# Epsilon folded into the Sqrt activation of the shared rsqrt helper, and the Wq low-half split moved to GpSimd

A Trainium2 kernel in raw Bass, reviewed for correctness before it was run.

## The reference

~~~python
import numpy as np
import jax
import jax.numpy as jnp
def _softmax(x, axis=-1):
    return jax.nn.softmax(x, axis=axis)
def _gelu(x):
    return jax.nn.gelu(x, approximate=True)
def _silu(x):
    return jax.nn.silu(x)
def _sigmoid(x):
    return jax.nn.sigmoid(x)
def _layernorm(x, axis=-1, eps=1e-05):
    m = jnp.mean(x, axis=axis, keepdims=True)
    v = jnp.var(x, axis=axis, keepdims=True)
    return (x - m) / jnp.sqrt(v + eps)
def _scatter_add(tgt, idx, src, axis=0):
    return tgt.at[idx].add(src)
def _segment_sum(src, seg, n):
    return jax.ops.segment_sum(src, seg, n)
kernel_name = 'mk_xattn_ffn_d2_seqx_r4_efc2e9'
def setup_inputs(seed: int=0):
    np.random.seed(seed)
    _w = jnp.asarray
    def _rec_inputs():
        import jax
        import jax.numpy as jnp
        _rk = jax.random.key(seed)
        x = -0.000125 + 0.9999 * jax.random.normal(jax.random.fold_in(_rk, 1), (2, 512, 1024), jnp.float32)
        _lenS = 512 - jax.random.randint(jax.random.fold_in(_rk, 7), (2,), 0, max(1, 512 // 4) + 1, jnp.int32)
        _lenS2 = 1024 - jax.random.randint(jax.random.fold_in(_rk, 8), (2,), 0, max(1, 1024 // 4) + 1, jnp.int32)
        _ctx_4096P = jax.random.normal(jax.random.fold_in(_rk, 11), (2, 16, 1024), jnp.float32)
        _ctx_4096c = jax.random.dirichlet(jax.random.fold_in(_rk, 511), 0.3 * jnp.ones((16,), jnp.float32), (2, 1024))
        _ctx_4096t = jnp.einsum('bsk,bkd->bsd', _ctx_4096c, _ctx_4096P)
        _ctx_4096t = _ctx_4096t * jax.lax.rsqrt(jnp.mean(jnp.square(_ctx_4096t)) + 1e-12) * 0.953939
        ctx_4096 = -5.72187e-05 + 0.999849 * (_ctx_4096t + 0.3 * jax.random.normal(jax.random.fold_in(_rk, 611), (2, 1024, 1024), jnp.float32))
        return (x, ctx_4096)
    x, ctx_4096 = _rec_inputs()
    def _L0_xattn_setup():
        import jax, jax.numpy as jnp
        import numpy as np
        QMIN = 0.0
        QMAX = 255.0
        def fake_quant(x, scale, zp):
            s = scale.reshape(())
            z = zp.reshape(())
            q = jnp.clip(jnp.round(x / s + z), QMIN, QMAX)
            return (q - z) * s
        key = jax.random.key(seed)
        k1, k2 = jax.random.split(key)
        B, M, K, N = (4, 512, 1024, 1024)
        x1 = jax.random.normal(k1, (B, M, K), dtype=jnp.float32)
        x2 = jax.random.normal(k2, (B, K, N), dtype=jnp.float32)
        x1_scale = jnp.full((1,), 8.0 / 255.0, dtype=jnp.float32)
        x1_zp = jnp.full((1,), 128.0, dtype=jnp.float32)
        x2_scale = jnp.full((1,), 8.0 / 255.0, dtype=jnp.float32)
        x2_zp = jnp.full((1,), 128.0, dtype=jnp.float32)
        return {'x1': x1, 'x2': x2, 'x1_scale': x1_scale, 'x1_zp': x1_zp, 'x2_scale': x2_scale, 'x2_zp': x2_zp}
    _L0_xattn_all = _L0_xattn_setup()
    _L0_xattn_in = {k: v for k, v in _L0_xattn_all.items() if k in ('x1_scale', 'x1_zp', 'x2_scale', 'x2_zp')}
    del _L0_xattn_all
    def _L0_ffn_setup():
        import jax, jax.numpy as jnp
        import numpy as np
        N_STREAMS = 4
        DIM = 256
        SINKHORN_ITERS = 50
        SINKHORN_TAU = 0.1
        RMS_EPS = 1.1920929e-07
        def sinkhorn_log(logits, num_iters=SINKHORN_ITERS, tau=SINKHORN_TAU):
            Z = logits / tau
            u0 = jnp.zeros(Z.shape[:-1], Z.dtype)
            v0 = jnp.zeros_like(u0)
            def step(carry, _):
                u, v = carry
                u = -jax.nn.logsumexp(Z + v[..., None, :], axis=-1)
                v = -jax.nn.logsumexp(Z + u[..., :, None], axis=-2)
                return ((u, v), None)
            (u, v), _ = jax.lax.scan(step, (u0, v0), None, length=num_iters)
            return jnp.exp(Z + u[..., :, None] + v[..., None, :])
        key = jax.random.key(seed)
        ks = jax.random.split(key, 6)
        B, T = (4, 512)
        n, C = (N_STREAMS, DIM)
        wd = n * C
        x = jax.random.normal(ks[0], (B, T, wd), dtype=jnp.float32)
        W_res = 0.01 * jax.random.normal(ks[1], (n * n, wd), dtype=jnp.float32)
        W_pre = 0.01 * jax.random.normal(ks[2], (n, wd), dtype=jnp.float32)
        W_post = 0.01 * jax.random.normal(ks[3], (n, wd), dtype=jnp.float32)
        H_res_base = jnp.full((n, n), -0.5, dtype=jnp.float32)
        H_res_base = H_res_base.at[jnp.arange(n), jnp.arange(n)].set(0.0)
        H_pre_base = jnp.zeros((n,), dtype=jnp.float32).at[0].set(1.0)
        H_post_base = jnp.zeros((n,), dtype=jnp.float32)
        gate = jnp.array([5.0], dtype=jnp.float32)
        W_branch = 1.0 / np.sqrt(C) * jax.random.normal(ks[4], (C, C), dtype=jnp.float32)
        return {'x': x, 'W_res': W_res, 'W_pre': W_pre, 'W_post': W_post, 'H_res_base': H_res_base, 'H_pre_base': H_pre_base, 'H_post_base': H_post_base, 'gate': gate, 'W_branch': W_branch}
    _L0_ffn_all = _L0_ffn_setup()
    _L0_ffn_in = {k: v for k, v in _L0_ffn_all.items() if k in ('W_res', 'W_pre', 'W_post', 'H_res_base', 'H_pre_base', 'H_post_base', 'gate', 'W_branch')}
    del _L0_ffn_all
    def _L1_xattn_setup():
        import jax, jax.numpy as jnp
        import numpy as np
        TEXT_DIM = 1024
        FEATURE_DIM = 1024
        def _xavier_uniform(key, shape):
            fan_in, fan_out = (shape[1], shape[0])
            limit = float(np.sqrt(6.0 / (fan_in + fan_out)))
            return jax.random.uniform(key, shape, jnp.float32, -limit, limit)
        key = jax.random.key(seed)
        k1, k2, k3, k4 = jax.random.split(key, 4)
        text = jax.random.normal(k1, (8, 512, TEXT_DIM), jnp.float32)
        features = jax.random.normal(k2, (8, 144, FEATURE_DIM), jnp.float32)
        Wq = _xavier_uniform(k3, (FEATURE_DIM, TEXT_DIM))
        bq = jnp.zeros((FEATURE_DIM,), jnp.float32)
        Wk = _xavier_uniform(k4, (FEATURE_DIM, FEATURE_DIM))
        bk = jnp.zeros((FEATURE_DIM,), jnp.float32)
        return {'text': text, 'features': features, 'Wq': Wq, 'bq': bq, 'Wk': Wk, 'bk': bk}
    _L1_xattn_all = _L1_xattn_setup()
    _L1_xattn_in = {k: v for k, v in _L1_xattn_all.items() if k in ('Wq', 'bq', 'Wk', 'bk')}
    del _L1_xattn_all
    def _L1_ffn_setup():
        import jax, jax.numpy as jnp
        import numpy as np
        D_MODEL = 1024
        D_HIDDEN = 2752
        RANK = 16
        BATCH, SEQ = (2, 512)
        def _matmul_lora(x, w, a, b, scale=1.0):
            out = jnp.einsum('bsd,hd->bsh', x, w)
            out = out + jnp.einsum('bsr,hr->bsh', jnp.einsum('bsd,rd->bsr', x, a), b) * scale
            return out
        key = jax.random.key(seed)
        ks = jax.random.split(key, 10)
        s = 0.02
        return {'x': jax.random.normal(ks[0], (BATCH, SEQ, D_MODEL), jnp.float32), 'gate_w': jax.random.normal(ks[1], (D_HIDDEN, D_MODEL), jnp.float32) * s, 'up_w': jax.random.normal(ks[2], (D_HIDDEN, D_MODEL), jnp.float32) * s, 'down_w': jax.random.normal(ks[3], (D_MODEL, D_HIDDEN), jnp.float32) * s, 'gate_a': jax.random.normal(ks[4], (RANK, D_MODEL), jnp.float32) * s, 'gate_b': jax.random.normal(ks[5], (D_HIDDEN, RANK), jnp.float32) * s, 'up_a': jax.random.normal(ks[6], (RANK, D_MODEL), jnp.float32) * s, 'up_b': jax.random.normal(ks[7], (D_HIDDEN, RANK), jnp.float32) * s, 'down_a': jax.random.normal(ks[8], (RANK, D_HIDDEN), jnp.float32) * s, 'down_b': jax.random.normal(ks[9], (D_MODEL, RANK), jnp.float32) * s}
    _L1_ffn_all = _L1_ffn_setup()
    _L1_ffn_in = {k: v for k, v in _L1_ffn_all.items() if k in ('gate_w', 'up_w', 'down_w', 'gate_a', 'gate_b', 'up_a', 'up_b', 'down_a', 'down_b')}
    del _L1_ffn_all
    return {'x': x, 'ctx_4096': ctx_4096, 'L0_xattn_x1_scale': _L0_xattn_in['x1_scale'], 'L0_xattn_x1_zp': _L0_xattn_in['x1_zp'], 'L0_xattn_x2_scale': _L0_xattn_in['x2_scale'], 'L0_xattn_x2_zp': _L0_xattn_in['x2_zp'], 'L0_ffn_W_res': _L0_ffn_in['W_res'], 'L0_ffn_W_pre': _L0_ffn_in['W_pre'], 'L0_ffn_W_post': _L0_ffn_in['W_post'], 'L0_ffn_H_res_base': _L0_ffn_in['H_res_base'], 'L0_ffn_H_pre_base': _L0_ffn_in['H_pre_base'], 'L0_ffn_H_post_base': _L0_ffn_in['H_post_base'], 'L0_ffn_gate': _L0_ffn_in['gate'], 'L0_ffn_W_branch': _L0_ffn_in['W_branch'], 'L1_xattn_Wq': _L1_xattn_in['Wq'], 'L1_xattn_bq': _L1_xattn_in['bq'], 'L1_xattn_Wk': _L1_xattn_in['Wk'], 'L1_xattn_bk': _L1_xattn_in['bk'], 'L1_ffn_gate_w': _L1_ffn_in['gate_w'], 'L1_ffn_up_w': _L1_ffn_in['up_w'], 'L1_ffn_down_w': _L1_ffn_in['down_w'], 'L1_ffn_gate_a': _L1_ffn_in['gate_a'], 'L1_ffn_gate_b': _L1_ffn_in['gate_b'], 'L1_ffn_up_a': _L1_ffn_in['up_a'], 'L1_ffn_up_b': _L1_ffn_in['up_b'], 'L1_ffn_down_a': _L1_ffn_in['down_a'], 'L1_ffn_down_b': _L1_ffn_in['down_b']}
def reference(x, ctx_4096, L0_xattn_x1_scale, L0_xattn_x1_zp, L0_xattn_x2_scale, L0_xattn_x2_zp, L0_ffn_W_res, L0_ffn_W_pre, L0_ffn_W_post, L0_ffn_H_res_base, L0_ffn_H_pre_base, L0_ffn_H_post_base, L0_ffn_gate, L0_ffn_W_branch, L1_xattn_Wq, L1_xattn_bq, L1_xattn_Wk, L1_xattn_bk, L1_ffn_gate_w, L1_ffn_up_w, L1_ffn_down_w, L1_ffn_gate_a, L1_ffn_gate_b, L1_ffn_up_a, L1_ffn_up_b, L1_ffn_down_a, L1_ffn_down_b):
    import jax
    import jax.numpy as jnp
    def _L0_xattn_ref(x1, x2, x1_scale, x1_zp, x2_scale, x2_zp):
        import jax, jax.numpy as jnp
        import numpy as np
        QMIN = 0.0
        QMAX = 255.0
        def fake_quant(x, scale, zp):
            s = scale.reshape(())
            z = zp.reshape(())
            q = jnp.clip(jnp.round(x / s + z), QMIN, QMAX)
            return (q - z) * s
        q1 = fake_quant(x1, x1_scale, x1_zp)
        q2 = fake_quant(x2, x2_scale, x2_zp)
        return jnp.matmul(q1, q2)
    def _L0_ffn_ref(x, W_res, W_pre, W_post, H_res_base, H_pre_base, H_post_base, gate, W_branch):
        import jax, jax.numpy as jnp
        import numpy as np
        N_STREAMS = 4
        DIM = 256
        SINKHORN_ITERS = 50
        SINKHORN_TAU = 0.1
        RMS_EPS = 1.1920929e-07
        def sinkhorn_log(logits, num_iters=SINKHORN_ITERS, tau=SINKHORN_TAU):
            Z = logits / tau
            u0 = jnp.zeros(Z.shape[:-1], Z.dtype)
            v0 = jnp.zeros_like(u0)
            def step(carry, _):
                u, v = carry
                u = -jax.nn.logsumexp(Z + v[..., None, :], axis=-1)
                v = -jax.nn.logsumexp(Z + u[..., :, None], axis=-2)
                return ((u, v), None)
            (u, v), _ = jax.lax.scan(step, (u0, v0), None, length=num_iters)
            return jnp.exp(Z + u[..., :, None] + v[..., None, :])
        B, T, nC = x.shape
        n = N_STREAMS
        C = nC // n
        x_norm = x * jax.lax.rsqrt(jnp.mean(x * x, axis=-1, keepdims=True) + RMS_EPS)
        H_res_logits = (x_norm @ W_res.T).reshape(B, T, n, n) + H_res_base
        H_pre_logits = x_norm @ W_pre.T + H_pre_base
        H_post_logits = x_norm @ W_post.T + H_post_base
        H_res = sinkhorn_log(H_res_logits)
        H_pre = jax.nn.softmax(H_pre_logits, axis=-1)
        H_post = jax.nn.softmax(H_post_logits, axis=-1)
        g = jax.nn.sigmoid(gate)[0]
        I = jnp.eye(n, dtype=H_res.dtype)
        H_res = (1.0 - g) * I + g * H_res
        x_streams = x.reshape(B, T, n, C)
        x_pre = jnp.einsum('btnc,btn->btc', x_streams, H_pre)
        y = x_pre @ W_branch
        x_mixed = jnp.einsum('btij,btjc->btic', H_res, x_streams)
        y_distributed = jnp.einsum('btc,btn->btnc', y, H_post)
        return (x_mixed + y_distributed).reshape(B, T, nC)
    def _L1_xattn_ref(text, features, Wq, bq, Wk, bk):
        import jax, jax.numpy as jnp
        import numpy as np
        TEXT_DIM = 1024
        FEATURE_DIM = 1024
        def _xavier_uniform(key, shape):
            fan_in, fan_out = (shape[1], shape[0])
            limit = float(np.sqrt(6.0 / (fan_in + fan_out)))
            return jax.random.uniform(key, shape, jnp.float32, -limit, limit)
        Q = jnp.einsum('btx,dx->btd', text, Wq) + bq
        K = jnp.einsum('bpx,dx->bpd', features, Wk) + bk
        scale = 1.0 / jnp.sqrt(jnp.asarray(K.shape[-1], K.dtype))
        scores = jnp.einsum('btd,bpd->btp', Q, K) * scale
        attn = jax.nn.softmax(scores, axis=-1)
        attended = jnp.einsum('btp,bpd->btd', attn, features)
        return attended
    def _L1_ffn_ref(x, gate_w, up_w, down_w, gate_a, gate_b, up_a, up_b, down_a, down_b):
        import jax, jax.numpy as jnp
        import numpy as np
        D_MODEL = 1024
        D_HIDDEN = 2752
        RANK = 16
        BATCH, SEQ = (2, 512)
        def _matmul_lora(x, w, a, b, scale=1.0):
            out = jnp.einsum('bsd,hd->bsh', x, w)
            out = out + jnp.einsum('bsr,hr->bsh', jnp.einsum('bsd,rd->bsr', x, a), b) * scale
            return out
        gate = _matmul_lora(x, gate_w, gate_a, gate_b)
        up = _matmul_lora(x, up_w, up_a, up_b)
        hidden = jax.nn.silu(gate) * up
        out = _matmul_lora(hidden, down_w, down_a, down_b)
        return out
    x = x + _L0_xattn_ref(_layernorm(x, axis=-1), ctx_4096, L0_xattn_x1_scale, L0_xattn_x1_zp, L0_xattn_x2_scale, L0_xattn_x2_zp)
    x = x + _L0_ffn_ref(_layernorm(x, axis=-1), L0_ffn_W_res, L0_ffn_W_pre, L0_ffn_W_post, L0_ffn_H_res_base, L0_ffn_H_pre_base, L0_ffn_H_post_base, L0_ffn_gate, L0_ffn_W_branch)
    x = x + _L1_xattn_ref(_layernorm(x, axis=-1), ctx_4096, L1_xattn_Wq, L1_xattn_bq, L1_xattn_Wk, L1_xattn_bk)
    x = x + _L1_ffn_ref(_layernorm(x, axis=-1), L1_ffn_gate_w, L1_ffn_up_w, L1_ffn_down_w, L1_ffn_gate_a, L1_ffn_gate_b, L1_ffn_up_a, L1_ffn_up_b, L1_ffn_down_a, L1_ffn_down_b)
    return x
_drawn_inputs = setup_inputs
def setup_inputs(seed=0):
    import zlib
    import numpy as np
    out = dict(_drawn_inputs(seed))
    spreads = {'L0_ffn_H_post_base': (0.0, 0.8), 'L1_xattn_bq': (0.0, 2.0), 'L1_xattn_bk': (0.0, 2.0)}
    factors = {'L0_ffn_W_res': 3.972,
     'L0_ffn_W_pre': 8.0,
     'L0_ffn_W_post': 8.0,
     'L0_ffn_H_res_base': 3.188,
     'L0_ffn_H_pre_base': 8.0,
     'L0_ffn_W_branch': 8.0,
     'L1_xattn_Wq': 8.0,
     'L1_xattn_Wk': 8.0,
     'L1_ffn_gate_w': 6.952,
     'L1_ffn_up_w': 6.668,
     'L1_ffn_down_w': 6.698,
     'L1_ffn_gate_a': 8.0,
     'L1_ffn_gate_b': 8.0,
     'L1_ffn_up_a': 8.0,
     'L1_ffn_up_b': 8.0,
     'L1_ffn_down_a': 8.0,
     'L1_ffn_down_b': 8.0}
    for name, (base, spread) in spreads.items():
        noise = np.random.default_rng([zlib.crc32(name.encode()), seed]).standard_normal(out[name].shape)
        drawn = base * np.exp(spread * noise) if base else spread * noise
        out[name] = jnp.asarray(drawn.astype(out[name].dtype))
    for name, factor in factors.items():
        out[name] = (out[name] * factor).astype(out[name].dtype)
    return out
~~~

## The kernel before

This version passed the check below.

Parts that the change does not touch are left out, as marked.

~~~python
from contextlib import ExitStack
import concourse.bass as bass
from concourse import mybir
P = 128
B, S, D = 2, 512, 1024
T = B * S
POS = 1024
NT = T // P
BT = S // P
KD = D // P
KP = POS // P
NST, CST = 4, D // 4
NLOG = NST * NST + 2 * NST
SINK_ITERS, SINK_TAU = 50, 0.1
RMS_EPS, LN_EPS = 1.1920929e-07, 1e-05
HID, RANK = 2752, 16
HT = -(-HID // P)
HTAIL = HID - (HT - 1) * P
HALF = 512
QHALF = 128.0
MAGIC = 1.5 * 2.0 ** 23
WS = 64.0
HS = 1.0 / 16.0
SINK_SCALE = 2.0 ** 120
F32, F16, BF16 = mybir.dt.float32, mybir.dt.float16, mybir.dt.bfloat16
ALU, ACT, AX = mybir.AluOpType, mybir.ActivationFunctionType, mybir.AxisListType
finished = {}
class Engine:
# ... lines 29 to 31 left out
    def start(self, waits):
        return max([self.clock] + [finished[id(s), v] + 0.1 for s, v in waits])
    def do(self, ins, *waits, mark=True, work=None):
        self.items.append((waits, ins, (self.sem, 1) if mark else None))
        self.count += bool(mark)
        self.clock = self.start(waits) + self.fixed + self.rate * (self.work if work is None else work)
        finished[id(self.sem), self.count] = self.clock
        return self.sem, self.count
# ... lines 40 to 61 left out
class Ring:
    def __init__(self, bufs):
        self.free = [(buf, ()) for buf in bufs]
    def take(self):
        while not self.free:
            yield None
        return self.free.pop(0)
    def give(self, buf, *marks):
        self.free.append((buf, marks))
    def retire(self, *bufs):
        marks = []
        for buf in bufs:
            while buf not in [b for b, _ in self.free]:
                yield None
            n = [b for b, _ in self.free].index(buf)
            marks += self.free.pop(n)[1]
        return marks
def interleave(*tasks):
    ready = [[-lead, n, task, lead] for n, (task, lead) in enumerate(tasks)]
    asleep = []
    while ready:
# ... lines 83 to 85 left out
        except StopIteration:
            ready.remove(turn)
            mark = ()
        if mark is None:
            ready.remove(turn)
            asleep.append(turn)
# ... lines 92 to 99 left out
def build(nc, x, ctx, ctx_t, consts, small_w, w_branch, wq, wk, bqk, gate_w, gate_tail, up_w,
          up_tail, down_w, down_tail, gate_a, gate_bt, up_a, up_bt, down_a, down_bt, out_t):
    stack = ExitStack()
    with stack:
        def sb(name, shape, dt):
            return stack.enter_context(nc.sbuf_tensor(name, shape, dt))
        def sem(name):
            return stack.enter_context(nc.semaphore(name))
        X = sb("X", [P, NT, D], F32)
        XT = sb("XT", [P, B, 2, KD, S], F16)
        POOL = sb("POOL", [P, 56 * 1024], F16)
        STG = sb("STG", [P, 3, D], F32)
        LORA = sb("LORA", [P, 2 * D + 2 * HID], F16)
        SM = sb("SM", [P, 320], F32)
        BST = sb("BST", [P, NT, 2, 6], F32)
        CST_ = sb("CST_", [P, NLOG + 5], F32)
        IDF = sb("IDF", [P, P], F32)
        IDB = sb("IDB", [P, P], BF16)
        KB = 512
        def region(kb, size):
            return POOL[:, kb * KB:(kb + size) * KB]
        H = region(0, 32).bitcast(F32).rearrange("p (g d) -> p g d", g=NT)
        Q1T = [region(16 * b + 8, 8).bitcast(BF16).rearrange("p (k t) -> p k t", k=KD) for b in range(B)]
        Q1 = [region(16 * b, 8).bitcast(BF16).rearrange("p (g d) -> p g d", g=BT) for b in range(B)]
        PT = [region(16 * b, 16).rearrange("p (s k t) -> p s k t", s=2, k=KD) for b in range(B)]
        Q2 = [region(32 + 16 * b, 16).bitcast(BF16).rearrange("p (k n) -> p k n", k=KP) for b in range(B)]
        M = region(32, 32).rearrange("p (k s n) -> p s k n", s=2, k=KD)
        CN = [region(at, 32).rearrange("p (s k n) -> p s k n", s=2, k=KP) for at in (32, 0)]
        H4 = region(32, 32).bitcast(F32).rearrange("p (g d) -> p g d", g=NT)
        WQ = region(64, 32).rearrange("p (s k n) -> p s k n", s=2, k=KD)
        WK = [region(96, 16).rearrange("p (k n) -> p k n", k=KD),
              XT[:, 1, :, :, :].rearrange("p s k t -> p (s k t)").rearrange("p (k n) -> p k n", k=KD)]
        AT = region(64, 16).rearrange("p (s k t) -> p s k t", s=2, k=KP)
        CT = region(80, 32).rearrange("p (s k n) -> p s k n", s=2, k=KD)
        Y = [XT[:, b, :, :, :].rearrange("p s k t -> p (s k t)").bitcast(F32)
             .rearrange("p (g d) -> p g d", g=BT) for b in range(B)]
        HIDT = region(0, 88).rearrange("p (j s t) -> p j s t", j=HT, s=2)
        SLAB = region(88, 24)
        GU = [SLAB[:, 2 * D * i:2 * D * (i + 1)].rearrange("p (s k c) -> p s k c", s=2, k=KD)
              for i in range(6)]
        DWN = [SLAB[:, 12 * KB * i:12 * KB * i + 2 * HT * P].rearrange("p (s k c) -> p s k c", s=2, k=HT)
# ... lines 141 to 143 left out
        STAGE = [STG[:, i, :] for i in range(3)] + \
                [XT[:, 0, 0, 4 * i:4 * (i + 1), :].rearrange("p k t -> p (k t)").bitcast(F32) for i in range(2)]
        HTT = [XT[:, 0, 1, 4 * i:4 * (i + 1), :].rearrange("p k t -> p (k t)")
               .rearrange("p (s k t) -> p s k t", s=2, k=KD) for i in range(2)]
        SMALL = LORA[:, 0:7 * 1024].bitcast(F32)
        C2 = SMALL[:, 0:1024]
        XPT = SMALL[:, 1280:1536].bitcast(F16).rearrange("p (s k t) -> p s k t", s=2, k=2)
        WB = SMALL[:, 1536:2048].bitcast(F16).rearrange("p (s k c) -> p s k c", s=2, k=2)
        WSM = SMALL[:, 2048:2048 + KD * NLOG].bitcast(F16).rearrange("p (s k c) -> p s k c", s=2, k=KD)
        SMF = SMALL[:, 2304:2304 + KD * NLOG].rearrange("p (k c) -> p k c", k=KD)
        WBF = SMALL[:, 2560:3072].rearrange("p (k c) -> p k c", k=2)
        DG = SMALL[:, 2560:3072].rearrange("p (n t) -> p n t", n=NST)
        LG = SMALL[:, 3072:3072 + NT * NLOG].rearrange("p (g c) -> p g c", g=NT)
        ZP = SMALL[:, 3264:3392]
        ZE = SMALL[:, 3392:3520]
        RS = SMALL[:, 3520:3552]
        RR = SMALL[:, 3552:3584]
        GA, GB = LORA[:, 0:D], LORA[:, D:D + HID]
        UA, UB = LORA[:, D + HID:2 * D + HID], LORA[:, 2 * D + HID:2 * D + 2 * HID]
        PAIR = [stack.enter_context(nc.psum_tensor(f"PAIR{i}", [P, 2 * HALF], F32)) for i in range(4)]
        def col(a, n=1):
            return SM[:, a:a + n]
        RQ1, RQ2, ZD1, ZD2, NS12, S12, KDD, GATE, OMG, TMP, C0, GSC = range(12)
        MV = SM[:, 16:32].rearrange("p (g c) -> p g c", c=2)
        VE, SQ, RST, NMR, NT1, RN, CTX_, ROWX = (SM[:, 32 + 8 * i:40 + 8 * i] for i in range(8))
        BQ16 = SM[:, 96:112].bitcast(F16).rearrange("p (k c) -> p k c", k=KD)
        BQF = SM[:, 112:128].rearrange("p (v k) -> p v k", v=2)
        VV = SM[:, 128:136]
        UF = SM[:, 136:144]
        U16 = SM[:, 144:152].bitcast(F16).rearrange("p (k c) -> p k c", k=KD)
        CTK = SM[:, 152:160]
        MXS, BIA, SUM_, RSM = (SM[:, 160 + 8 * i:168 + 8 * i] for i in range(4))
        PRE, POST = SM[:, 192:224], SM[:, 224:256]
        PX, RX, RX2, PR = (SM[:, 256 + 8 * i:264 + 8 * i] for i in range(4))
        ONES16 = sb("ONES16", [P, P], BF16)
        ONESF = sb("ONESF", [P, P], F32)
        HR = sb("HR", [P, NT * NST * NST], F32)
        pe = Engine(sem("s_pe"), 0.0, 0.00042, HALF)
        dve = Engine(sem("s_dve"), 0.07, 0.00104, 16)
        act = Engine(sem("s_act"), 0.2, 0.00083, D)
        pool = Engine(sem("s_pool"), 0.1, 0.00095, D)
        sp = Engine(sem("s_sp"), 0.0, 0.0, 0)
        pairs = Ring([0, 1, 2, 3])
        stg = Ring(range(3))
        x_stage = Ring([3, 4])
        stg_slot = [Slot(sem(f"s_stg{i}")) for i in range(5)]
        x_slot = [Slot(sem(f"s_x{g}")) for g in range(NT)]
        cst_slot, smw_slot, bqk_slot = Slot(sem("s_cst")), Slot(sem("s_smw")), Slot(sem("s_bqk"))
        out_slot = [Slot(sem(f"s_out{i}")) for i in range(2)]
        def mm3(dst, l_hi, l_lo, r_hi, r_lo, first, last, *waits, work=HALF):
            pe.do(lambda e: e.matmul(dst, l_hi, r_hi, start=first, stop=False), *waits, mark=False, work=work)
            pe.do(lambda e: e.matmul(dst, l_hi, r_lo, start=False, stop=False), mark=False, work=work)
            return pe.do(lambda e: e.matmul(dst, l_lo, r_hi, start=False, stop=last), mark=last, work=work)
        load_consts = sp.dma(cst_slot, CST_[:, :], consts)
        id0 = pool.do(lambda e: e.memset(IDF[:, :], 0.0))
        idf = pool.do(lambda e: e.affine_select(out=IDF[:, :], in_=IDF[:, :], compare_op=ALU.not_equal,
                                                fill=1.0, base=0, pattern=[[-1, P]],
                                                channel_multiplier=1), id0)
        id1 = pool.do(lambda e: e.memset(IDB[:, :], 0.0))
        idb = pool.do(lambda e: e.affine_select(out=IDB[:, :], in_=IDB[:, :], compare_op=ALU.not_equal,
                                                fill=1.0, base=0, pattern=[[-1, P]],
                                                channel_multiplier=1), id1)
        pool.do(lambda e: e.memset(ONES16[:, :], 1.0))
        ones = pool.do(lambda e: e.memset(ONESF[:, :], 1.0))
        s1, z1, s2, z2, gt = (CST_[:, NLOG + i:NLOG + i + 1] for i in range(5))
        V = dve.do
        V(lambda e: e.reciprocal(col(RQ1), s1), load_consts)
        V(lambda e: e.reciprocal(col(RQ2), s2))
        V(lambda e: e.tensor_scalar(col(ZD1), z1, -QHALF, None, ALU.add))
        V(lambda e: e.tensor_scalar(col(ZD2), z2, -QHALF, None, ALU.add))
        c = V(lambda e: e.tensor_tensor(col(S12), s1, s2, ALU.mult))
        c = V(lambda e: e.tensor_scalar(col(NS12), col(S12), -1.0, None, ALU.mult), c)
        c = V(lambda e: e.tensor_tensor(col(KDD), col(ZD1), col(ZD2), ALU.mult), c)
        c = V(lambda e: e.tensor_scalar(col(KDD), col(KDD), float(POS), None, ALU.mult), c)
        quant_consts = V(lambda e: e.tensor_tensor(col(KDD), col(KDD), col(S12), ALU.mult), c)
        arrived = {}
        def load(key, src, rows=P):
            s, free = yield from stg.take()
            arrived[key] = (s, STAGE[s][0:rows, :], sp.dma(stg_slot[s], STAGE[s][0:rows, :], src, *free))
            yield free[0] if free else load_consts
        def staged(key):
            while key not in arrived:
                yield None
            yield arrived[key][2]
            return arrived[key]
        def need(marks, key):
            while (key not in marks) if isinstance(marks, dict) else (len(marks) <= key):
                yield None
            return marks[key]
        x_in = {}
        for g in range(BT):
            x_in[g] = sp.dma(x_slot[g], X[:, g, :], x[g * P:(g + 1) * P, :])
        def early_loads():
            for k in range(KP):
                yield from load(("q", 0, k), ctx[0, k * P:(k + 1) * P, :])
            for g in range(BT, NT):
                x_in[g] = sp.dma(x_slot[g], X[:, g, :], x[g * P:(g + 1) * P, :])
            for k in range(KP):
                yield from load(("q", 1, k), ctx[1, k * P:(k + 1) * P, :])
            for k in range(KD):
                yield from load(("wq", k), wq[k * P:(k + 1) * P, :])
                yield from load(("wk", k), wk[k * P:(k + 1) * P, :])
        def rsqrt(dst, src, t1, w, mul=None):
            a = act.do(lambda e: e.activation(t1, src, ACT.Sqrt), w, work=8)
            yield a
            a = V(lambda e: e.reciprocal(dst, t1), a)
            yield a
            a = V(lambda e: e.tensor_tensor(t1, dst, dst, ALU.mult), a)
            yield a
            a = V(lambda e: e.tensor_tensor(t1, t1, src, ALU.mult), a)
            yield a
            a = V(lambda e: e.tensor_scalar(t1, t1, -0.5, 1.5, ALU.mult, ALU.add), a)
            yield a
            return V(lambda e: e.tensor_tensor(dst, dst, t1, ALU.mult), a)
        def layer_norm_terms(tiles, ready):
            for g in tiles:
                w = yield from need(ready, g)
                yield w
                for h in range(2):
                    a = V(lambda e, g=g, h=h: e.bn_stats(BST[:, g, h, :], X[:, g, h * HALF:(h + 1) * HALF]),
                          w, work=HALF)
                yield a
                a = V(lambda e, g=g: e.bn_aggr(MV[:, g, :], BST[:, g, :, :].rearrange("p h c -> p (h c)")), a)
                yield a
            g0, g1 = tiles[0], tiles[-1] + 1
            a = V(lambda e: e.tensor_scalar(VE[:, g0:g1], MV[:, g0:g1, 1], LN_EPS, None, ALU.add), a)
            yield a
            a = yield from rsqrt(RST[:, g0:g1], VE[:, g0:g1], NT1[:, g0:g1], a)
            yield a
            a = V(lambda e: e.scalar_tensor_tensor(NMR[:, g0:g1], MV[:, g0:g1, 0], -1.0, RST[:, g0:g1],
                                                   ALU.mult, ALU.mult), a)
            yield a
            return a
        def normalise(dst, g, *waits):
            return act.do(lambda e: e.activation(dst, X[:, g, :], ACT.Identity, bias=NMR[:, g:g + 1],
                                                 scale=RST[:, g:g + 1]), *waits)
        def quantise(tile, src, dst, scale, zero, *waits):
            a = act.do(lambda e: e.activation(tile, src, ACT.Relu, bias=zero, scale=scale), *waits)
            yield a
            a = V(lambda e: e.tensor_scalar(tile, tile, 255.0, MAGIC, ALU.min, ALU.add), a, work=HALF)
            yield a
            return pool.do(lambda e: e.tensor_scalar(dst, tile, 1.0, -(MAGIC + QHALF), ALU.mult, ALU.add), a)
        q2_done, q1_pe, q1t_done, prod_pe, x1 = {}, {}, {}, {}, {}
        def quant_context(b, odd):
            for k in range(odd, KP, 2):
                i, t, got = yield from staged(("q", b, k))
                a = yield from quantise(t, t, Q2[b][:, k, :], col(RQ2), z2, got, quant_consts)
                stg.give(i, a)
                q2_done[b, k] = a
        def quant_tile(b, t, st):
# ... lines 294 to 296 left out
            yield a
            a = yield from quantise(STAGE[i], STAGE[i], Q1[b][:, t, :], col(RQ1), z1, a, quant_consts)
            (x_stage if g < NT - 2 else stg).give(i, a)
            yield a
            pr, free = yield from pairs.take()
# ... lines 302 to 306 left out
            yield m
            a = act.do(lambda e: e.activation(Q1T[b][:, :, t * P:(t + 1) * P], dst, ACT.Copy), m)
            pairs.give(pr, a)
            q1t_done[g] = a
        def quant_x():
# ... lines 312 to 321 left out
        def quant_product(b):
# ... lines 323 to 331 left out
            yield a
            c2 = V(lambda e, pr=pr: e.tensor_scalar(C2, PAIR[pr][:, :], col(ZD1), col(NS12),
                                                    ALU.mult, ALU.mult), a, quant_consts, *c2_read, work=D)
            pairs.give(pr, c2)
            for t in range(BT):
                yield (yield from need(q1t_done, b * BT + t))
# ... lines 338 to 345 left out
            ct = CTX_[:, b * BT:(b + 1) * BT]
            a = V(lambda e, pr=pr: e.tensor_scalar(ct, PAIR[pr][:, 0:BT], col(ZD2), col(NS12),
                                                   ALU.mult, ALU.mult), a)
            pairs.give(pr, a)
            ctd = V(lambda e: e.tensor_scalar(ct, ct, col(KDD), None, ALU.add), a, c2)
            for t in range(BT):
                g = b * BT + t
# ... lines 353 to 360 left out
                r = V(lambda e, g=g: e.scalar_tensor_tensor(X[:, g, :], C2, CTX_[:, g:g + 1], X[:, g, :],
                                                            ALU.add, ALU.add), ctd, work=D)
                c2_read[:] = [r]
                yield a
                r = V(lambda e, g=g, pr=pr: e.scalar_tensor_tensor(X[:, g, :], PAIR[pr][:, :], col(S12),
                                                                   X[:, g, :], ALU.mult, ALU.add), a, r, work=D)
                pairs.give(pr, r)
                x1[g] = r
        def transpose_tile(src, dst, w, free):
            pr, pfree = yield from pairs.take()
            for k in range(KD):
                a = pe.do(lambda e, k=k, pr=pr: e.transpose(
                    PAIR[pr][:, k * P:(k + 1) * P], src[:, k * P:(k + 1) * P], IDF[:, :]),
                    w, idf, *pfree, mark=(k == KD - 1), work=4 * P)
            yield a
            ps = PAIR[pr][:, :].rearrange("p (k t) -> p k t", k=KD)
            hi = act.do(lambda e: e.activation(dst[:, 0], ps, ACT.Copy), a, *free)
            yield hi
            lo = V(lambda e: e.tensor_tensor(dst[:, 1], ps, dst[:, 0], ALU.subtract), hi, work=D)
            pairs.give(pr, lo)
            return a, lo
        w_done, m_pe, m_lo, bias = {}, {}, {}, {}
        def split_weights(name, hi_of, lo_of):
            for d in range(KD):
                hi_t, lo_t = hi_of[:, d, :], lo_of[:, d, :]
                i, t, got = yield from staged((name, d))
                hi = act.do(lambda e, t=t, hi_t=hi_t: e.activation(hi_t, t, ACT.Copy, scale=WS), got)
                yield hi
                lo = V(lambda e, t=t, lo_t=lo_t, hi_t=hi_t: e.scalar_tensor_tensor(
                    lo_t, t, WS, hi_t, ALU.mult, ALU.subtract), hi, work=D)
                stg.give(i, lo)
                w_done[name, d] = lo
        def bias_products():
            pr, free = yield from pairs.take()
            for base, wt_hi, wt_lo, c0_ in ((0, WK[0], WK[1], 0), (HALF, WQ[:, 0], WQ[:, 1], 2)):
                for n in range(KD):
                    for d in range(KD):
                        for first, last, wt in ((d == 0, False, wt_hi), (False, d == KD - 1, wt_lo)):
                            a = pe.do(lambda e, n=n, d=d, pr=pr, wt=wt, base=base, c0_=c0_, first=first,
                                      last=last: e.matmul(
                                PAIR[pr][:, base + 2 * n:base + 2 * n + 2], wt[:, d, n * P:(n + 1) * P],
                                BQ16[:, d, c0_:c0_ + 2], start=first, stop=last),
                                w_done["wq", KD - 1], w_done["wk", KD - 1], bq_done, *free, mark=last, work=P)
                    yield a
            vp = PAIR[pr][:, 0:2 * KD].rearrange("p (k c) -> p k c", c=2)
            up = PAIR[pr][:, HALF:HALF + 2 * KD].rearrange("p (k c) -> p k c", c=2)
            for psv, dst in ((vp, VV), (up, UF)):
                s = V(lambda e, psv=psv, dst=dst: e.tensor_copy(dst, psv[:, :, 0]), a)
                yield s
                s = V(lambda e, psv=psv, dst=dst: e.tensor_tensor(dst, psv[:, :, 1], dst, ALU.add), s)
                yield s
            pairs.give(pr, s)
            s = V(lambda e: e.tensor_scalar(VV, VV, 1.0 / WS / 32.0, None, ALU.mult), s)
            s = V(lambda e: e.tensor_copy(U16[:, :, 0], UF), s)
            yield s
            bias[0] = V(lambda e: e.tensor_tensor(U16[:, :, 1], UF, U16[:, :, 0], ALU.subtract), s)
        def m_product():
            for xt in range(KD):
# ... lines 419 to 422 left out
                for d in range(KD):
                    w = [(yield from need(w_done, ("wq", d))), (yield from need(w_done, ("wk", d)))]
                    if xt == 0:
                        yield w[1]
# ... lines 427 to 433 left out
                yield a
                hi = act.do(lambda e, xt=xt, pr=pr: e.activation(M[:, 0, xt, :], PAIR[pr][:, :], ACT.Copy,
                                                                 scale=1.0 / WS / WS), a, q2_free)
                yield hi
                lo = V(lambda e, xt=xt, pr=pr: e.scalar_tensor_tensor(
                    M[:, 1, xt, :], PAIR[pr][:, :], 1.0 / WS / WS, M[:, 0, xt, :], ALU.mult,
                    ALU.subtract), hi, work=D)
                pairs.give(pr, lo)
                m_lo[xt] = lo
        sp.dma(smw_slot, SMF, small_w)
        smw = sp.dma(smw_slot, WBF, w_branch)
        bqk_in = sp.dma(bqk_slot, BQF, bqk)
        small = {}
        def small_weights():
            yield smw
            a = act.do(lambda e: e.activation(WSM[:, 0, :, :], SMF, ACT.Copy, scale=WS), smw, work=NLOG * KD)
            small["wsm"] = V(lambda e: e.scalar_tensor_tensor(
                WSM[:, 1, :, :].rearrange("p k c -> p (k c)"), SMF.rearrange("p k c -> p (k c)"), WS,
                WSM[:, 0, :, :].rearrange("p k c -> p (k c)"), ALU.mult, ALU.subtract), a, work=NLOG * KD)
            a = act.do(lambda e: e.activation(WB[:, 0, :, :], WBF, ACT.Copy, scale=WS), smw, work=HALF)
            yield a
            small["wb"] = V(lambda e: e.scalar_tensor_tensor(WB[:, 1, :, :], WBF, WS, WB[:, 0, :, :],
                                                             ALU.mult, ALU.subtract), a, work=HALF)
            dg_free[:] = [small["wb"]]
        for v in range(2):
            a = V(lambda e, v=v: e.tensor_copy(BQ16[:, :, 2 * v], BQF[:, v, :]), bqk_in)
            bq_done = V(lambda e, v=v: e.tensor_tensor(BQ16[:, :, 2 * v + 1], BQF[:, v, :],
                                                       BQ16[:, :, 2 * v], ALU.subtract), a)
        a = V(lambda e: e.tensor_tensor(PX, BQF[:, 0, :], BQF[:, 1, :], ALU.mult), bqk_in)
        px = V(lambda e: e.tensor_reduce(col(TMP), PX, AX.X, ALU.add), a)
        a = act.do(lambda e: e.activation(col(GATE), gt, ACT.Exp, scale=-1.0), load_consts, work=1)
        a = V(lambda e: e.tensor_scalar(col(GATE), col(GATE), 1.0, None, ALU.add), a)
        a = V(lambda e: e.reciprocal(col(GATE), col(GATE)), a)
        V(lambda e: e.tensor_scalar(col(OMG), col(GATE), -1.0, 1.0, ALU.mult, ALU.add), a)
        gate = V(lambda e: e.tensor_scalar(col(GSC), col(GATE), 1.0 / SINK_SCALE, None, ALU.mult), a)
        a = pe.do(lambda e: e.matmul(PAIR[0][:, 0:1], ONESF[:, :], col(TMP), start=True, stop=True), px, ones)
        c0 = V(lambda e: e.tensor_copy(col(C0), PAIR[0][:, 0:1]), a)
        pairs.free[0] = (0, (c0,))
        h_done, lg_done, soft, hres = {}, {}, {}, {}
# ... lines 473 to 479 left out
        def second_tile(g, st):
            b, t = g // BT, g % BT
            gone = q1_pe[b * BT + BT - 1] if t < 2 else (yield from need(prod_pe, b * BT + BT - 1))
            h_done[g] = normalise(H[:, g, :], g, st, gone)
            yield h_done[g]
            i, free = yield from htt.take()
            _, split = yield from transpose_tile(H[:, g, :], HTT[i], h_done[g], free)
            yield split
            pr, pfree = yield from pairs.take()
            for k in range(KD):
                a = mm3(PAIR[pr][:, 0:NLOG], HTT[i][:, 0, k, :], HTT[i][:, 1, k, :], WSM[:, 0, k, :],
                        WSM[:, 1, k, :], k == 0, k == KD - 1, split, small["wsm"], *pfree, work=P)
            htt.give(i, a)
            yield a
            a = V(lambda e: e.tensor_copy(LG[:, g, :], PAIR[pr][:, 0:NLOG]), a)
            pairs.give(pr, a)
            raw[g] = a
        raw = {}
        def logits(b):
            for t in range(BT):
                a = yield from need(raw, b * BT + t)
            gs = slice(b * BT, (b + 1) * BT)
            s = V(lambda e: e.tensor_tensor(RN[:, gs], RST[:, gs], RST[:, gs], ALU.mult), a)
            s = V(lambda e: e.tensor_tensor(RN[:, gs], RN[:, gs], MV[:, gs, 1], ALU.mult), s)
            s = V(lambda e: e.tensor_scalar(RX[:, gs], RN[:, gs], RMS_EPS, None, ALU.add), s)
            s = yield from rsqrt(RN[:, gs], RX[:, gs], RX2[:, gs], s)
            s = V(lambda e: e.tensor_scalar(RN[:, gs], RN[:, gs], 1.0 / WS, None, ALU.mult), s)
            yield s
            for g in range(b * BT, (b + 1) * BT):
                r = V(lambda e, g=g: e.scalar_tensor_tensor(
                    LG[:, g, :], LG[:, g, :], RN[:, g:g + 1], CST_[:, 0:NLOG], ALU.mult, ALU.add), s)
            lg_done[b] = r
        NE = BT * NST * NST
        def mixing_weights(b):
            lg = yield from need(lg_done, b)
            g0, g1 = b * BT, (b + 1) * BT
            n16 = BT * NST
            zp, ze = ZP[:, b * NE:(b + 1) * NE], ZE[:, b * NE:(b + 1) * NE]
            rs, rr = RS[:, b * n16:(b + 1) * n16], RR[:, b * n16:(b + 1) * n16]
            zp4 = zp.rearrange("p (i g j) -> p i g j", i=NST, g=BT)
            for i in range(NST):
                s = V(lambda e, i=i: e.tensor_scalar(zp4[:, i, :, :], LG[:, g0:g1, NST * i:NST * (i + 1)],
                                                     1.0 / SINK_TAU, None, ALU.mult), lg)
            row = (lambda v: v.rearrange("p (a j) -> p a j", j=NST),
                   lambda v: v.unsqueeze(2).to_broadcast([P, n16, NST]),
                   lambda v: v.rearrange("p (a j) -> p a j", j=NST))
            column = (lambda v: v.rearrange("p (i a) -> p a i", i=NST),
# ... lines 527 to 531 left out
            yield s
            s = V(lambda e: e.tensor_tensor(flat(zp), flat(zp), bcast(rs), ALU.subtract), s, work=NE)
            yield s
            s = act.do(lambda e: e.activation(ze, zp, ACT.Exp), s, work=NE)
            yield s
            s = V(lambda e: e.tensor_reduce(rs, red(ze), AX.X, ALU.add), s, work=NE)
            yield s
            s = act.do(lambda e: e.activation(rr, rs, ACT.Ln), s, work=NE)
            yield s
            s = V(lambda e: e.tensor_tensor(flat(zp), flat(zp), bcast(rr), ALU.subtract), s, work=NE)
            yield s
            red, bcast, flat = column
            s = V(lambda e: e.tensor_reduce(rs, red(zp), AX.X, ALU.max), s, work=NE)
            yield s
            s = V(lambda e: e.tensor_tensor(flat(zp), flat(zp), bcast(rs), ALU.subtract), s, work=NE)
            yield s
            s = act.do(lambda e: e.activation(ze, zp, ACT.Exp, scale=0.5), s, work=NE)
            yield s
            s = V(lambda e: e.scalar_tensor_tensor(zp, ze, SINK_SCALE, ze, ALU.mult, ALU.mult), s, work=NE)
            yield s
            for n in range(2 * SINK_ITERS - 1):
                red, bcast, flat = row if n % 2 else column
                s = V(lambda e, red=red: e.tensor_reduce(rs, red(zp), AX.X, ALU.add), s, work=NE)
                yield s
                s = V(lambda e: e.reciprocal(rr, rs), s, work=NE)
# ... lines 557 to 560 left out
            hr = HR[:, b * NE:(b + 1) * NE]
            s = V(lambda e: e.tensor_scalar(hr, zp, col(GSC), None, ALU.mult), s, gate, work=NE)
            yield s
            hd = hr.rearrange("p (i g j) -> p i g j", i=NST, g=BT)
            for i in range(NST):
                r = V(lambda e, i=i: e.tensor_scalar(hd[:, i, :, i], hd[:, i, :, i], col(OMG), None,
                                                     ALU.add), s)
            hres[b] = r
        def stream_weights(b):
            lg = yield from need(lg_done, b)
            g0, g1 = b * BT, (b + 1) * BT
            n16 = BT * NST
            px_, rx_ = PX[:, g0:g1], PR[:, g0:g1]
            for n, dst in enumerate((PRE, POST)):
                dst = dst[:, b * n16:(b + 1) * n16]
                d3 = dst.rearrange("p (g c) -> p g c", c=NST)
                src = LG[:, g0:g1, NST * NST + NST * n:NST * NST + NST * (n + 1)]
                bc = [P, BT, NST]
                s = V(lambda e, src=src: e.tensor_reduce(px_, src, AX.X, ALU.max), lg, px)
                yield s
                s = V(lambda e, src=src, d3=d3: e.tensor_tensor(d3, src, px_.unsqueeze(2).to_broadcast(bc),
                                                                ALU.subtract), s)
                yield s
                s = act.do(lambda e, dst=dst: e.activation(dst, dst, ACT.Exp), s, work=n16)
                yield s
                s = V(lambda e, d3=d3: e.tensor_reduce(px_, d3, AX.X, ALU.add), s)
                yield s
                s = V(lambda e: e.reciprocal(rx_, px_), s)
# ... lines 589 to 591 left out
            soft[b] = V(lambda e: e.tensor_scalar(POST[:, b * n16:(b + 1) * n16], POST[:, b * n16:(b + 1) * n16],
                                                  1.0 / WS, None, ALU.mult), s)
        dg_free, xpt_free, x2, y_pe = [], [], {}, {}
        held_y = Ring(range(2))
        def branch_product(b):
            sw = yield from need(soft, b)
            for t in range(BT):
# ... lines 599 to 601 left out
                for n in range(NST):
                    a = act.do(lambda e, g=g, n=n: e.activation(DG[:, n, :], IDF[:, :], ACT.Copy,
                                                                scale=PRE[:, NST * g + n:NST * g + n + 1]),
                               sw, idf, *dg_free, work=P)
                yield a
# ... lines 607 to 616 left out
                xp = PAIR[pr][:, 0:2 * P].rearrange("p (k t) -> p k t", k=2)
                hi = act.do(lambda e, xp=xp: e.activation(XPT[:, 0, :, :], xp, ACT.Copy), a, *xpt_free, work=2 * P)
                yield hi
                lo = V(lambda e, xp=xp: e.tensor_tensor(XPT[:, 1, :, :], xp, XPT[:, 0, :, :],
                                                        ALU.subtract), hi, work=2 * P)
                yield lo
                for k in range(2):
                    a = mm3(PAIR[pr][:, HALF:HALF + CST], XPT[:, 0, k, :], XPT[:, 1, k, :], WB[:, 0, k, :],
                            WB[:, 1, k, :], k == 0, k == 1, lo, small["wb"], work=CST)
                xpt_free[:] = [a]
                y_pe[g] = (a, pr)
                yield a
        def mix(b):
            hd = HR[:, b * NE:(b + 1) * NE].rearrange("p (i g j) -> p i g j", i=NST, g=BT)
            hr = yield from need(hres, b)
            for t in range(BT):
# ... lines 633 to 638 left out
                for sj in range(NST):
                    for si in range(NST):
                        prev[si] = V(lambda e, t=t, si=si, sj=sj, h=h, xs=xs: e.scalar_tensor_tensor(
                            xs(si), h(sj), hd[:, si, t, sj:sj + 1], xs(si), ALU.mult, ALU.add),
                            h_done[g], prev[si], work=CST)
                    yield prev[0]
                y, pr = yield from need(y_pe, g)
                for si in range(NST):
                    r = V(lambda e, si=si, xs=xs, g=g, pr=pr: e.scalar_tensor_tensor(
                        xs(si), PAIR[pr][:, HALF:HALF + CST], POST[:, NST * g + si:NST * g + si + 1],
                        xs(si), ALU.mult, ALU.add), y, prev[si], work=CST)
                pairs.give(pr, r)
                held_y.give(None)
                x2[g] = r
                yield r
        retired = []
        n3, tr3, xt_done, pt_done, pt_pe, ctk = {}, {}, {}, {}, {}, {}
        def third_norm(b, odd):
            if b == 0:
                yield from need(lg_done, 1)
                gone = yield from stg.retire(3 + odd)
                gone = gone + (yield from htt.retire(odd))
                retired.append(gone)
                while len(retired) < 2:
                    yield None
                gone = retired[0] + retired[1]
            else:
# ... lines 666 to 673 left out
        def project(b):
# ... lines 675 to 678 left out
            tr3_all = [tr3[b * BT + t] for t in range(BT)]
            bi = yield from need(bias, 0)
            m_done = yield from need(m_lo, KD - 1)
            pr, free = yield from pairs.take()
# ... lines 683 to 693 left out
            s = V(lambda e: e.tensor_copy(cb, cp[:, :, 0]), a)
            s = V(lambda e: e.tensor_tensor(cb, cp[:, :, 1], cb, ALU.add), s)
            pairs.give(pr, s)
            s = V(lambda e: e.tensor_scalar(cb, cb, 1.0 / WS, col(C0), ALU.mult, ALU.add), s, c0)
            ctk[b] = V(lambda e: e.tensor_scalar(cb, cb, 1.0 / 32.0, None, ALU.mult), s)
            for n in range(0, KD, 2):
                pr, free = yield from pairs.take()
# ... lines 701 to 708 left out
                for m in (n, n + 1):
                    ps = PAIR[pr][:, (m - n) * HALF:(m - n + 1) * HALF]
                    f = act.do(lambda e, m=m, ps=ps: e.activation(ps, ps, ACT.Identity, scale=1.0 / 32.0,
                                                                  bias=VV[:, m:m + 1]), a, work=HALF)
                    hi = act.do(lambda e, m=m, ps=ps: e.activation(PT[b][:, 0, m, :], ps, ACT.Copy), f,
# ... lines 714 to 825 left out
        GRP = 3
        lf = {}
        def load_factor(name, dst, src, which, scale, free):
            width = src.shape[1]
            for n0 in range(0, width, D):
# ... lines 831 to 848 left out
        def load_factors():
# ... lines 850 to 855 left out
            yield from load_factor("ub", UB, up_bt, 2, 1.0, gone)
        def prep_chunks(src, dst, fa, fb, nk, width, kp, dst_free, factor_done, fa_cols, fb_cols):
            s, free = yield from stg.take()
            st = STAGE[s][0:kp, 0:nk * width].rearrange("p (k c) -> p k c", k=nk)
# ... lines 860 to 952 left out
        DA, DB = LORA[:, D:D + HID], LORA[:, 0:D]
        PIECES = ((0, 8), (8, 16), (16, HT - 1), (HT - 1, HT))
# ... lines 955 to 1057 left out
def kernel(**inputs):
# ... lines 1059 to 1090 left out
    args = [nc.dram_tensor(k, v.shape, mybir.dt.from_np(v.dtype), kind="ExternalInput").ap()
            for k, v in arrays.items()]
    out_t = nc.dram_tensor("out_t", (D, T), F32, kind="ExternalOutput").ap()
# ... lines 1094 to 1097 left out
~~~

## The change

The change shortens the dependent chain behind each layer norm and behind the RMS scale of the stream mixer. ScalarE now takes Sqrt of the variance with epsilon as a bias column, while VectorE forms variance plus epsilon beside it for the Newton step. It also takes load off VectorE during the weight phase. For every Wq row block, ScalarE scales the staged tile in place by `WS` and GpSimd subtracts the fp16 high half to produce the low half.

~~~diff
--- before.py
+++ after.py
@@ -163,8 +163,9 @@
         PAIR = [stack.enter_context(nc.psum_tensor(f"PAIR{i}", [P, 2 * HALF], F32)) for i in range(4)]
         def col(a, n=1):
             return SM[:, a:a + n]
         RQ1, RQ2, ZD1, ZD2, NS12, S12, KDD, GATE, OMG, TMP, C0, GSC = range(12)
+        EPS_COLUMN = {LN_EPS: 12, RMS_EPS: 13}
         MV = SM[:, 16:32].rearrange("p (g c) -> p g c", c=2)
         VE, SQ, RST, NMR, NT1, RN, CTX_, ROWX = (SM[:, 32 + 8 * i:40 + 8 * i] for i in range(8))
         BQ16 = SM[:, 96:112].bitcast(F16).rearrange("p (k c) -> p k c", k=KD)
         BQF = SM[:, 112:128].rearrange("p (v k) -> p v k", v=2)
@@ -204,8 +205,10 @@
                                                 fill=1.0, base=0, pattern=[[-1, P]],
                                                 channel_multiplier=1), id1)
         pool.do(lambda e: e.memset(ONES16[:, :], 1.0))
         ones = pool.do(lambda e: e.memset(ONESF[:, :], 1.0))
+        pool.do(lambda e: e.memset(col(EPS_COLUMN[LN_EPS]), LN_EPS))
+        eps_done = pool.do(lambda e: e.memset(col(EPS_COLUMN[RMS_EPS]), RMS_EPS))
         s1, z1, s2, z2, gt = (CST_[:, NLOG + i:NLOG + i + 1] for i in range(5))
         V = dve.do
         V(lambda e: e.reciprocal(col(RQ1), s1), load_consts)
         V(lambda e: e.reciprocal(col(RQ2), s2))
@@ -242,10 +245,11 @@
                 yield from load(("q", 1, k), ctx[1, k * P:(k + 1) * P, :])
             for k in range(KD):
                 yield from load(("wq", k), wq[k * P:(k + 1) * P, :])
                 yield from load(("wk", k), wk[k * P:(k + 1) * P, :])
-        def rsqrt(dst, src, t1, w, mul=None):
-            a = act.do(lambda e: e.activation(t1, src, ACT.Sqrt), w, work=8)
+        def rsqrt(dst, var, src, t1, eps, w):
+            V(lambda e: e.tensor_scalar(src, var, eps, None, ALU.add), w)
+            a = act.do(lambda e: e.activation(t1, var, ACT.Sqrt, bias=col(EPS_COLUMN[eps])), w, eps_done, work=8)
             yield a
             a = V(lambda e: e.reciprocal(dst, t1), a)
             yield a
             a = V(lambda e: e.tensor_tensor(t1, dst, dst, ALU.mult), a)
@@ -265,11 +269,9 @@
                 yield a
                 a = V(lambda e, g=g: e.bn_aggr(MV[:, g, :], BST[:, g, :, :].rearrange("p h c -> p (h c)")), a)
                 yield a
             g0, g1 = tiles[0], tiles[-1] + 1
-            a = V(lambda e: e.tensor_scalar(VE[:, g0:g1], MV[:, g0:g1, 1], LN_EPS, None, ALU.add), a)
-            yield a
-            a = yield from rsqrt(RST[:, g0:g1], VE[:, g0:g1], NT1[:, g0:g1], a)
+            a = yield from rsqrt(RST[:, g0:g1], MV[:, g0:g1, 1], VE[:, g0:g1], NT1[:, g0:g1], LN_EPS, a)
             yield a
             a = V(lambda e: e.scalar_tensor_tensor(NMR[:, g0:g1], MV[:, g0:g1, 0], -1.0, RST[:, g0:g1],
                                                    ALU.mult, ALU.mult), a)
             yield a
@@ -378,15 +380,24 @@
             yield hi
             lo = V(lambda e: e.tensor_tensor(dst[:, 1], ps, dst[:, 0], ALU.subtract), hi, work=D)
             pairs.give(pr, lo)
             return a, lo
+        on_pool = range(KD)
         w_done, m_pe, m_lo, bias = {}, {}, {}, {}
         def split_weights(name, hi_of, lo_of):
             for d in range(KD):
                 hi_t, lo_t = hi_of[:, d, :], lo_of[:, d, :]
                 i, t, got = yield from staged((name, d))
                 hi = act.do(lambda e, t=t, hi_t=hi_t: e.activation(hi_t, t, ACT.Copy, scale=WS), got)
                 yield hi
+                if name == "wq" and d in on_pool:
+                    a = act.do(lambda e, t=t: e.activation(t, t, ACT.Copy, scale=WS), hi)
+                    yield a
+                    lo = pool.do(lambda e, t=t, lo_t=lo_t, hi_t=hi_t: e.tensor_tensor(
+                        lo_t, t, hi_t, ALU.subtract), a, work=2.3 * D)
+                    stg.give(i, lo)
+                    w_done[name, d] = lo
+                    continue
                 lo = V(lambda e, t=t, lo_t=lo_t, hi_t=hi_t: e.scalar_tensor_tensor(
                     lo_t, t, WS, hi_t, ALU.mult, ALU.subtract), hi, work=D)
                 stg.give(i, lo)
                 w_done[name, d] = lo
@@ -500,10 +511,9 @@
                 a = yield from need(raw, b * BT + t)
             gs = slice(b * BT, (b + 1) * BT)
             s = V(lambda e: e.tensor_tensor(RN[:, gs], RST[:, gs], RST[:, gs], ALU.mult), a)
             s = V(lambda e: e.tensor_tensor(RN[:, gs], RN[:, gs], MV[:, gs, 1], ALU.mult), s)
-            s = V(lambda e: e.tensor_scalar(RX[:, gs], RN[:, gs], RMS_EPS, None, ALU.add), s)
-            s = yield from rsqrt(RN[:, gs], RX[:, gs], RX2[:, gs], s)
+            s = yield from rsqrt(RN[:, gs], RN[:, gs], RX[:, gs], RX2[:, gs], RMS_EPS, s)
             s = V(lambda e: e.tensor_scalar(RN[:, gs], RN[:, gs], 1.0 / WS, None, ALU.mult), s)
             yield s
             for g in range(b * BT, (b + 1) * BT):
                 r = V(lambda e, g=g: e.scalar_tensor_tensor(
~~~

## The check

The check is the build for the chip, then a run in the instruction-level simulator with its race detector on. The run must end, and the outputs must be finite and agree with the reference within bounds. The ways it can end:

A. it passes
B. a data race: two accesses to the same memory (SBUF, PSUM or DRAM) that nothing orders, a PSUM bank conflict among them
C. a semaphore race: a wait that different increments can meet, or an increment or clear that is not ordered with a wait and can change what the wait sees
D. deadlock or hang: instructions wait on each other for ever, whether the build finds the cycle, the simulator stops, or the run times out
E. NaN or inf turns up in an output or on the way
F. wrong values: finite, but they differ from the reference by more than the check allows
G. a read of memory that was never written or still holds another tile's data, or an access out of bounds
H. the build refuses the kernel: no space, an operand or instruction that the hardware rules do not allow, or a check of the builder such as low-precision accumulation
I. the chip stops the program with an error

## The review, before the run

**Least trusted: `RN` in `logits`.**
- The call is now `rsqrt(RN[:, gs], RN[:, gs], RX[:, gs], RX2[:, gs], RMS_EPS, s)`, so `dst` and `var` are the same four columns.
- Inside, `V(lambda e: e.tensor_scalar(src, var, eps, None, ALU.add), w)` reads `RN`, and its mark is dropped. `reciprocal(dst, t1)` later overwrites `RN` and waits only for the Sqrt.
- Number the product that makes `RN` as DVE count n. The add is then n+1. The Sqrt waits for n, not n+1, so the Sqrt's mark does not prove that the add has finished.
- The old code had that proof, because Sqrt read `RX` and waited for the add.
- What remains is VectorE queue order. The add is issued before the reciprocal and streams four elements, and the reciprocal also waits for a ScalarE round trip.
- This is a same-engine write after read, not a read of an unfinished write. The Trainium skill's VectorE page documents stale data for same-engine read-after-write; it describes no failure for this direction.
- A detector that also wants a semaphore here would report it, unless an interleaved DVE instruction already waited for n+1 or later. `mixing_weights(0)` may supply such a wait for batch 1. Batch 0 is less certain.

**Rest of `rsqrt`.**
- `src` is written at n+1 and read by `t1 * src`, which waits for the mark of `dst * dst`. That mark is a higher count on the same in-order semaphore, so the read is ordered.
- ScalarE's read of `RN` is ordered before the reciprocal by the Sqrt's mark.
- In the layer-norm call `var` is `MV[:, g0:g1, 1]` and `dst` is `RST`, so nothing aliases. `w` is the last `bn_aggr`, which covers earlier tiles by count.
- Reuse of `NT1` and `VE` by a later norm is ordered by that norm's own later DVE mark.

**Epsilon columns.**
- `range(12)` uses columns 0 to 11, the new ones are 12 and 13, and `MV` starts at 16.
- Both memsets run on Pool. `eps_done` is the second one's mark, so it covers the first, and every Sqrt waits for it.
- The bias is a [P, 1] fp32 column, and the variance input matches its output shape. The Newton step still uses variance plus epsilon, so the numerics are unchanged.

**Wq split.**
- DMA writes `t`. `hi` reads it after `got`.
- The in-place `activation(t, t, ACT.Copy, scale=WS)` waits for `hi`, so `hi` has consumed the unscaled tile.
- Pool waits for that second ScalarE mark, which also covers the write of `hi_t`.
- `stg.give(i, lo)` releases the slot only after Pool's read. The next DMA into it waits for that Pool mark.
- `m_product` takes both marks through `need(w_done, ...)`. A Pool mark implies `hi_t` is written, through the chain Pool, then second Copy, then `hi`.
- `bias_products` waits for `w_done["wq", KD - 1]`. The eight Pool splits are emitted in order, so that count covers all eight. It indexes the dictionary directly and relies on running after that entry exists; the task wiring is not shown.
- Scaling by 64 is exact in fp32 for these weights. The subtraction rounds to fp16 as before.
- GpSimd reads SBUF only, with no PSUM operand. fp32 minus fp16 into fp16 is plain elementwise work, and all operands are [128, 1024].

**Counts, progress and reuse.**
- Every `do` here is marked, and each wait names a mark already emitted. Program order across engines is therefore a topological order and no cycle arises.
- Each of these engine semaphores is raised only by its own engine.
- The WQ region's next users, `AT` and `CT`, follow PE reads that themselves wait for Pool.
- No PSUM bank gains an accessor.
- The emission order shifts because Pool is modelled at 2.3 times `D`. A hazard hidden by the old schedule could surface, but nothing visible shows one.

The `RN` overwrite is the only place without an explicit semaphore, and in-order VectorE execution should keep it right.

Chances: A 63%, B 24%, C 1%, D 2%, E 1%, F 3%, G 2%, H 3%, I 1%.

Forecast: A

## The result

The version failed with a data race.

~~~text
RaceCondition: Single-core race (core 0)
WRITE(SM) without proper synchronization with prior op READ(SM) which is DVE instruction #148, but this WRITE is only synchronized with DVE instructions through #147.
Prior Instruction I-1579 : DVE TensorScalarPtr wait:S[s_dve]>=147 out=[dt.float32@SM_set+264:[[320, 128], [1, 4]]] in=[dt.float32@SM_set+72:[[320, 128], [1, 4]], 0.00000011920929] op0=AluOpType.add reverse0=False op1=AluOpType.bypass reverse1=False apply_transpose=False is_tensor_scalar_addr=False is_scalar_tensor_tensor=False is_tensor_tensor_scan=False negate_second_output=False  update:S[s_dve]++1
Current Instruction I-1581 : DVE Reciprocal wait:S[s_act]>=64 out=[dt.float32@SM_set+72:[[320, 128], [1, 4]]] in=[dt.float32@SM_set+272:[[320, 128], [1, 4]]]  update:S[s_dve]++1
~~~

## The repair

A later version passed the same check. Against the failing version:

~~~diff
--- before.py
+++ after.py
@@ -241,22 +241,22 @@
                 yield from load(("q", 0, k), ctx[0, k * P:(k + 1) * P, :])
             for g in range(BT, NT):
                 x_in[g] = sp.dma(x_slot[g], X[:, g, :], x[g * P:(g + 1) * P, :])
             for k in range(KP):
                 yield from load(("q", 1, k), ctx[1, k * P:(k + 1) * P, :])
             for k in range(KD):
                 yield from load(("wq", k), wq[k * P:(k + 1) * P, :])
                 yield from load(("wk", k), wk[k * P:(k + 1) * P, :])
         def rsqrt(dst, var, src, t1, eps, w):
-            V(lambda e: e.tensor_scalar(src, var, eps, None, ALU.add), w)
+            v = V(lambda e: e.tensor_scalar(src, var, eps, None, ALU.add), w)
             a = act.do(lambda e: e.activation(t1, var, ACT.Sqrt, bias=col(EPS_COLUMN[eps])), w, eps_done, work=8)
             yield a
-            a = V(lambda e: e.reciprocal(dst, t1), a)
+            a = V(lambda e: e.reciprocal(dst, t1), a, v)
             yield a
             a = V(lambda e: e.tensor_tensor(t1, dst, dst, ALU.mult), a)
             yield a
             a = V(lambda e: e.tensor_tensor(t1, t1, src, ALU.mult), a)
             yield a
             a = V(lambda e: e.tensor_scalar(t1, t1, -0.5, 1.5, ALU.mult, ALU.add), a)
             yield a
             return V(lambda e: e.tensor_tensor(dst, dst, t1, ALU.mult), a)
         def layer_norm_terms(tiles, ready):
~~~

## Why

**Where the message points.** The addresses decode through the column map. `SM_set+72` is `RN`, because `VE, SQ, RST, NMR, NT1, RN` step by 8 from 32. `+264` is `RX` and `+272` is `RX2`, because `PX, RX, RX2, PR` step by 8 from 256. The immediate 0.00000011920929 is `RMS_EPS`. Four columns starting at 72 are `RN[:, 0:4]`, so this is the call in `logits(0)`:

`s = yield from rsqrt(RN[:, gs], RN[:, gs], RX[:, gs], RX2[:, gs], RMS_EPS, s)`

**The fault.** `dst` and `var` are the same columns in this call. Inside the helper, these lines make the race:

- `V(lambda e: e.tensor_scalar(src, var, eps, None, ALU.add), w)` reads `RN`, and its mark is thrown away.
- The Sqrt activation also reads `var`, and waits for `w` and `eps_done`.
- `a = V(lambda e: e.reciprocal(dst, t1), a)` writes `RN`, and waits only for the Sqrt.

**The counts.** The add is I-1579. It waits for `S[s_dve]>=147` and is itself DVE instruction #148. So `w`, the product that forms `RN`, is count 147. The Sqrt is handed that same `w`, so its completion proves DVE work through 147 and nothing later. The reciprocal, I-1581, waits for `S[s_act]>=64`, which by the code is the Sqrt's mark. It therefore inherits order through #147. It overwrites bytes that #148 reads, so #148 is unordered against it. That is the printed complaint: "only synchronized with DVE instructions through #147".

**Why the earlier version was clean.** There the add wrote `RX`, and `rsqrt(RN[:, gs], RX[:, gs], RX2[:, gs], s)` made the Sqrt read `RX` and wait for the add. The Sqrt's mark then covered the add's read of `RN`. Moving epsilon into the bias took the add off the path to the reciprocal, and that proof went with it.

**Why the layer-norm call does not have the fault.** It uses `var = MV[:, g0:g1, 1]` and `dst = RST[:, g0:g1]`, so the add and the reciprocal share no bytes. The later read of `src` in `t1 * src` is also ordered. It waits for the mark of `dst * dst`, whose count on `s_dve` is above the add's.

**The repair.** `v = V(...)` keeps the add's mark, and `a = V(lambda e: e.reciprocal(dst, t1), a, v)` waits for it. The write of `RN` then starts only after #148 has completed. This is a cure: a real semaphore wait closes the missing edge. It does not suppress the report. The add still runs beside the Sqrt, so that overlap is kept. Both changed lines are needed, and the repair changes nothing else.

The Wq split to GpSimd and the two epsilon memsets are unchanged in the version that passed, so they are not part of this failure.

**Not settled.** The report names only batch 0. Whether batch 1 would also have been reported is not shown. Giving the second call a `dst` separate from `var` would remove the overlap as well (not run).

## On a chip

Harm on a chip looks unlikely, but no run on a chip is shown. In the code the four-element add stands earlier in the VectorE queue, and the reciprocal also waits for a ScalarE round trip. The Trainium skill's page "PSUM — Partial Sum Buffer" calls that queue strict FIFO. Its page "VectorE: DVE Perf Modes" reports stale data for same-engine reads after writes, but gives no measurement for a write after a read.

## The review in hindsight

The review found the cause, the two instructions and the count arithmetic: its n and n+1 are the tool's 147 and 148. It also suspected batch 0 more than batch 1, and batch 0 is the one the report names. It still chose A and gave B 24%.

The step that went wrong is "in-order VectorE execution should keep it right". That judges what the engine would do, while the check runs a race detector that looks for a semaphore proof. The review did name a detector that wants a semaphore here, but its forecast still rested on queue order.

The passing kernel held a hint. The VectorE write of `C2` in `quant_product` takes `*c2_read`, and `c2_read[:] = [r]` stores the mark of a VectorE instruction that reads `C2`. That is a same-engine write after read, guarded by an explicit mark.

The hoped-for cover from another task could be narrowed too; the review offered `mixing_weights(0)` for batch 1 alone. For batch 0, `mixing_weights(0)` starts with `need(lg_done, b)`, which `logits(0)` sets only after its `rsqrt` has returned, so it cannot supply the missing wait. Other tasks might still have done so, since the task wiring is left out of the listing, but the suspicion stayed open and leaned to B.

## What to carry to other kernels

When an operation is moved off a dependency chain to run beside it, list every buffer it reads as well as the one it writes, and check who overwrites those reads next. A dropped mark is a warning: some later instruction must still prove that the operation finished. Check helper calls where an output argument aliases an input, since a helper that is clean for one caller can race for another. Under this race detector a write after a read on VectorE, like this one, needs a wait that proves the read finished or an explicit drain; queue order alone was refused.
